# A change to a kernel

A Trainium2 kernel in Tile for eight cores. Each change is traced through the code before it is run; then its result is given, and at the end why.

## The inputs

From the reference program:

~~~python
kernel_name = 'mk_flamingo_gated_d1_seqx_r4_930535'
~~~

The reference program's inputs, by name, type and shape, before any split over the cores:

~~~text
x: bfloat16 [16, 128, 1024]
ctx_4096: bfloat16 [16, 128, 1024]
g_xattn: bfloat16 [1]
g_ffn: bfloat16 [1]
L0_xattn_Wq: bfloat16 [512, 128]
L0_xattn_Wk: bfloat16 [512, 128]
L0_xattn_Wv: bfloat16 [512, 128]
L0_xattn_Wo: bfloat16 [128, 512]
L0_xattn_bo: bfloat16 [128]
L0_xattn_g: bfloat16 [1, 128, 1]
L0_ffn_w_gate: bfloat16 [2752, 1024]
L0_ffn_w_up: bfloat16 [2752, 1024]
L0_ffn_w_down: bfloat16 [1024, 2752]
~~~

## The kernel

This version passes the check below.

~~~python
import numpy as np
from concourse import mybir
from concourse.masks import make_identity
def input_shard_spec():
    ax = ("core_a", "core_b", "hbm")
    return {
        "x": (ax, None, None),
        "ctx_4096": (ax, None, None),
        "L0_ffn_w_gate": (None, ax),
        "L0_ffn_w_up": (None, ax),
        "L0_ffn_w_down": (ax, None),
    }
F32 = mybir.dt.float32
BF = mybir.dt.bfloat16
ACT = mybir.ActivationFunctionType
ALU = mybir.AluOpType
AX = mybir.AxisListType
EPS = 1e-5
NI = 2752
NJ = 43
GU_CHUNKS = [(0, 6), (6, 12), (12, 17), (17, 22)]
D_CHUNKS = [(0, 11), (11, 22)]
GROUPS = [list(range(8))]
def gu_cols(t0, t1):
    return sum(256 if t < 21 else 128 for t in range(t0, t1))
class Sched:
    def __init__(self, caps):
        self.caps = caps
        self.tasks = []
        self.by = {}
        self.arrive = {}
    def data(self, name, t):
        self.arrive[name] = t
    def add(self, name, eng, cost, deps, fn, alloc=(), uses=(), boost=0.0):
        opts = eng if isinstance(eng, dict) else {eng: cost}
        d = dict(name=name, opts=opts, deps=list(deps), fn=fn, alloc=list(alloc), uses=list(uses) + [k for k, _ in alloc], boost=boost, prio=0.0)
        assert name not in self.by, name
        self.tasks.append(d)
        self.by[name] = d
    def cost(self, t, e, start):
        c = t["opts"][e]
        if e == "PE":
            c = c / (1250.0 if start < 44 else 1950.0)
        return c
    def run(self):
        succ = {}
        for t in self.tasks:
            for d in t["deps"]:
                if d not in self.arrive:
                    assert d in self.by, (t["name"], d)
                    succ.setdefault(d, []).append(t["name"])
        memo = {}
        def tail(n):
            if n not in memo:
                t = self.by[n]
                c = min(self.cost(t, e, 100.0) for e in t["opts"]) + 0.25
                memo[n] = c + max([tail(s) for s in succ.get(n, ())], default=0.0)
            return memo[n]
        for t in reversed(self.tasks):
            t["prio"] = tail(t["name"]) + t["boost"]
        users = {}
        tagof = {}
        for t in self.tasks:
            for k, tag in t["alloc"]:
                tagof[k] = tag
            for k in t["uses"]:
                users.setdefault(k, []).append(t["name"])
        left = {k: len(v) for k, v in users.items()}
        lastuse = {k: 0.0 for k in users}
        slots = {tag: [0.0] * n for tag, n in self.caps.items()}
        fin = dict(self.arrive)
        fineng = {}
        free = {}
        todo = list(self.tasks)
        while todo:
            cand = []
            for t in todo:
                if any(d not in fin for d in t["deps"]):
                    continue
                slot_t = 0.0
                ok = True
                need = {}
                for k, tag in t["alloc"]:
                    need[tag] = need.get(tag, 0) + 1
                for tag, n in need.items():
                    s = sorted(slots[tag])
                    if len(s) < n:
                        ok = False
                    else:
                        slot_t = max(slot_t, s[n - 1] + 0.25)
                if not ok:
                    continue
                for e in t["opts"]:
                    r = slot_t
                    for d in t["deps"]:
                        lat = 0.0 if d in self.arrive else (0.13 if fineng.get(d) == e else 0.25)
                        r = max(r, fin[d] + lat)
                    est = max(free.get(e, 0.0), r)
                    cand.append((est, -t["prio"], t, e))
            assert cand, [t["name"] for t in todo][:20]
            m = min(c[0] for c in cand)
            best = min((c for c in cand if c[0] <= m + 0.12), key=lambda c: (c[1], c[0] + self.cost(c[2], c[3], c[0])))
            lk = [c for c in cand if c[3] == best[3] and c[0] <= best[0] + 0.5 and c[1] < best[1] - 100.0]
            if lk:
                best = min(lk, key=lambda c: (c[0], c[1]))
            est, _, t, e = best
            end = est + self.cost(t, e, est)
            free[e] = end
            fin[t["name"]] = end
            fineng[t["name"]] = e
            for k, tag in t["alloc"]:
                slots[tag].remove(min(slots[tag]))
            for k in t["uses"]:
                left[k] -= 1
                lastuse[k] = max(lastuse[k], end)
                if left[k] == 0:
                    slots[tagof[k]].append(lastuse[k])
            todo.remove(t)
            t["fn"](e)
        return max(fin.values())
def kernel(tc, ins, outs):
    nc = tc.nc
    out = outs[0]
    x_d, ctx_d = ins["x"], ins["ctx_4096"]
    wg_d, wu_d, wd_d = ins["L0_ffn_w_gate"], ins["L0_ffn_w_up"], ins["L0_ffn_w_down"]
    I16 = mybir.dt.int16
    from contextlib import ExitStack
    ET = mybir.EngineType
    with ExitStack() as es:
        es.enter_context(tc.manual_schedule(engines={ET.PE, ET.Activation, ET.DVE, ET.Pool, ET.SP}))
        P = es.enter_context(tc.sbuf_pool(name="const", bufs=1))
        PS = es.enter_context(tc.psum_pool(name="ps", bufs=1))
        A_cm = tc.sbuf_pool(name="att", bufs=1)
        A = A_cm.__enter__()
        def ps_mm(name="mm"):
            return PS.tile([128, 512], F32, name=name, tag="mm", bufs=2)
        def ps_big(name="big"):
            return PS.tile([128, 1024], F32, name=name, tag="big", bufs=2)
        def ps_tr(name="tr"):
            return PS.tile([128, 1024], BF, name=name, tag="tr", bufs=2)
        nc.scalar.preload_act_table_set("natural_log_exp_and_others")
        ident = P.tile([128, 128], BF, name="ident")
        make_identity(nc, ident[:])
        raw0 = P.tile([128, 11264], BF, name="raw0", tag="u0")
        raw1 = P.tile([128, 11264], BF, name="raw1", tag="u1")
        gu_n = raw0[:, 0:NJ * 128].rearrange("p (j h) -> p j h", h=128)
        wd_n = raw0[:, NJ * 128:NJ * 128 + NI]
        wk_n = raw1[:, 0:512].rearrange("p (t c) -> p t c", c=128)
        wq_n = raw1[:, 512:1024].rearrange("p (t c) -> p t c", c=128)
        wo_n = raw1[:, 1024:1536]
        wv_n = raw1[0:64, 1536:2560].rearrange("p (t c) -> p t c", c=128)
        woT = raw1[0:64, 2560:3584].rearrange("p (t c) -> p t c", c=128)
        junk = raw1[:, 3584:3584 + 2816]
        junk2 = raw1[:, 6400:6400 + NI]
        xs = P.tile([128, 2, 1024], BF, name="xs")
        cs = P.tile([128, 2, 1024], BF, name="cs")
        bo_r = P.tile([1, 128], BF, name="bo_r")
        g_b = P.tile([128, 1], BF, name="g_b")
        gg_b = P.tile([1, 2], BF, name="gg_b")
        nc.sync.dma_start(out=wk_n, in_=ins["L0_xattn_Wk"].rearrange("(t p) c -> p t c", p=128))
        nc.scalar.dma_start(out=cs[:, 0, :], in_=ctx_d[0, :, :])
        nc.sync.dma_start(out=xs[:, 0, :], in_=x_d[0, :, :])
        nc.scalar.dma_start(out=wq_n, in_=ins["L0_xattn_Wq"].rearrange("(t p) c -> p t c", p=128))
        nc.sync.dma_start(out=gu_n[:, 0:21, :], in_=wg_d[0:2688, :].rearrange("(q j) h -> q j h", j=21))
        nc.sync.dma_start(out=gu_n[:, 21:42, :], in_=wu_d[0:2688, :].rearrange("(q j) h -> q j h", j=21))
        nc.sync.dma_start(out=gu_n[0:64, 42, :], in_=wg_d[2688:2752, :])
        nc.sync.dma_start(out=gu_n[64:128, 42, :], in_=wu_d[2688:2752, :])
        nc.sync.dma_start(out=wd_n, in_=wd_d[:, :])
        nc.sync.dma_start(out=cs[:, 1, :], in_=ctx_d[1, :, :])
        nc.sync.dma_start(out=xs[:, 1, :], in_=x_d[1, :, :])
        nc.gpsimd.dma_start(out=wv_n, in_=ins["L0_xattn_Wv"].rearrange("(h e) c -> e h c", e=64))
        nc.gpsimd.dma_start(out=wo_n, in_=ins["L0_xattn_Wo"][:, :])
        nc.gpsimd.dma_start(out=bo_r[:], in_=ins["L0_xattn_bo"].rearrange("(o p) -> o p", o=1))
        nc.gpsimd.dma_start(out=g_b[:], in_=ins["L0_xattn_g"].rearrange("a p o -> (a p) o"))
        nc.gpsimd.dma_start(out=gg_b[:, 0:1], in_=ins["g_xattn"].rearrange("(p o) -> p o", o=1))
        nc.gpsimd.dma_start(out=gg_b[:, 1:2], in_=ins["g_ffn"].rearrange("(p o) -> p o", o=1))
        ones = P.tile([128, 128], BF, name="ones")
        nc.vector.memset(ones[:], 1.0)
        ones_f = P.tile([128, 128], F32, name="ones_f")
        nc.vector.memset(ones_f[:], 1.0)
        eps_c = P.tile([128, 1], F32, name="eps_c")
        nc.vector.memset(eps_c[:], EPS)
        ln_c = P.tile([128, 1], F32, name="ln_c")
        nc.vector.memset(ln_c[:], float(10.0 * np.log(2.0)))
        blkm = P.tile([16, 16, 64], BF, name="blkm")
        nc.gpsimd.tensor_scalar(blkm[:], ident[0:16, 0:16].unsqueeze(2).to_broadcast([16, 16, 64]), -1.0, None, ALU.mult)
        ones_r = P.tile([1, 512], BF, name="ones_r")
        nc.vector.memset(ones_r[:], 1.0)
        tiny_c = P.tile([128, 1], F32, name="tiny_c")
        nc.vector.memset(tiny_c[:], 1e-26)
        guG = [P.tile([128, 8, gu_cols(a, b)], BF, name=f"guG{i}", tag=f"guG{i}") for i, (a, b) in enumerate(GU_CHUNKS)]
        mine_s = P.tile([1, 4], F32, name="mine_s")
        every_s = P.tile([1, 8, 4], F32, name="every_s")
        guT = P.tile([128, 22, 2, 128], BF, name="guT", tag="guT")
        dT = P.tile([128, 22, 128], BF, name="dT")
        nc.gpsimd.memset(dT[64:128, 21, :], 0.0)
        guf2 = guT[:].rearrange("p t g m -> p (t g m)")
        df = dT[:].rearrange("p t m -> p (t m)")
        cc_cm = tc.collective(replica_groups=GROUPS, shared_outs=[every_s[:]] + [g[:] for g in guG], sems=5)
        cc = cc_cm.__enter__()
        S = cc.sems
        wqT = P.tile([128, 512], BF, name="wqT")
        wkT = P.tile([128, 512], BF, name="wkT")
        U = P.tile([128, 8, 128], BF, name="U")
        x2T = P.tile([128, 2, 8, 128], BF, name="x2T")
        acc = P.tile([128, 4], F32, name="acc")
        acc3 = P.tile([128, 4], F32, name="acc3")
        nc.vector.memset(acc3[:], 0.0)
        scl = P.tile([128, 4], F32, name="scl")
        rcp = P.tile([128, 4], F32, name="rcp")
        sums = P.tile([128, 4], F32, name="sums")
        coef = P.tile([128, 1], F32, name="coef")
        tg = P.tile([128, 2], F32, name="tg")
        cf = P.tile([128, 3], F32, name="cf")
        cff = cf[:, 2:3]
        guf = raw0[:, 0:NJ * 128]
        wdv = wd_n[:, 0:2688].rearrange("h (q j) -> h j q", j=21)
        inter = [None, None]
        inter[0] = P.tile([128, 22, 128], BF, name="inter0")
        K = Sched({"mm": 2, "big": 2, "tr": 2, "ctxT": 1, "ke": 2, "kT": 2, "xn": 1, "mxT": 2, "e": 2, "eT": 2, "sq": 1, "rn": 1, "z": 1, "TT": 1, "MT": 1, "gs": 2, "ysb": 2})
        for n, t in (("wk", 3.0), ("ctx0", 3.5), ("x0", 4.2), ("wq", 3.8), ("gate", 7.1), ("up", 9.9), ("rem", 9.9), ("down", 12.6), ("ctx1", 13.5), ("x1d", 14.3), ("small", 7.0), ("gg", 14.0)):
            K.data(n, t)
        T = {}
        def ev(n=1024):
            return {"ACT": 0.025 + 0.00086 * n}
        def cp(e, dst, srcap):
            if e == "ACT":
                nc.scalar.copy(dst, srcap)
            else:
                nc.vector.tensor_copy(dst, srcap)
        def small_w(nm, src, dst):
            def pe(e):
                T["t" + nm] = pt = ps_tr()
                for t in range(4):
                    nc.tensor.transpose(pt[:, t * 128:(t + 1) * 128], src[:, t, :], ident[:])
            K.add(nm + "tr", "PE", 512, [nm], pe, alloc=[("t" + nm, "tr")])
            K.add(nm + "T", ev(512), 0, [nm + "tr"], lambda e: cp(e, dst[:], T["t" + nm][:, 0:512]), uses=["t" + nm])
        small_w("wk", wk_n, wkT)
        small_w("wq", wq_n, wqT)
        def wo_pe(e):
            T["two"] = pt = ps_tr()
            for h in range(8):
                nc.tensor.transpose(pt[0:64, h * 128:(h + 1) * 128], wo_n[:, h * 64:(h + 1) * 64], ident[:])
        K.add("wotr", "PE", 1024, ["small"], wo_pe, alloc=[("two", "tr")])
        K.add("woT", ev(1024), 0, ["wotr"], lambda e: cp(e, woT.rearrange("p h c -> p (h c)"), T["two"][0:64, :]), uses=["two"])
        def u_pe(hh):
            def f(e):
                T["pu%d" % hh] = pu = ps_mm("pu")
                for h in range(4):
                    nc.tensor.matmul(pu[:, h * 128:(h + 1) * 128], lhsT=wv_n[:, hh * 4 + h, :], rhs=woT[:, hh * 4 + h, :], start=True, stop=True)
            return f
        for hh in range(2):
            K.add("U%dpe" % hh, "PE", 512, ["woT"], u_pe(hh), alloc=[("pu%d" % hh, "mm")])
            K.add("U%d" % hh, {"ACT": 0.48, "DVE": 0.6}, 0, ["U%dpe" % hh],
                  lambda e, hh=hh: cp(e, U[:, hh * 4:hh * 4 + 4, :].rearrange("p h c -> p (h c)"), T["pu%d" % hh][:]), uses=["pu%d" % hh])
        K.add("sg", "ACT", 2.45, ["gate"], lambda e: nc.scalar.activation(junk[:, 0:21 * 128], guf[:, 0:21 * 128], ACT.Abs, accum_out=acc3[:, 0:1]))
        K.add("su", "ACT", 2.45, ["up"], lambda e: nc.scalar.activation(junk[:, 0:21 * 128], guf[:, 21 * 128:42 * 128], ACT.Abs, accum_out=acc3[:, 1:2]))
        K.add("sr", "DVE", 0.2, ["rem"], lambda e: nc.vector.tensor_reduce(out=acc[:, 0:1], in_=guf[:, 42 * 128:], axis=AX.X, op=ALU.add, apply_absolute_value=True))
        K.add("sd", "ACT", 2.5, ["down"], lambda e: nc.scalar.activation(junk2, wd_n, ACT.Abs, accum_out=acc3[:, 2:3]))
        def f_sadd(e):
            nc.vector.tensor_tensor(acc3[0:64, 0:1], acc3[0:64, 0:1], acc[0:64, 0:1], ALU.add)
            nc.vector.tensor_tensor(acc3[64:128, 1:2], acc3[64:128, 1:2], acc[64:128, 0:1], ALU.add)
        K.add("sadd", "DVE", 0.14, ["sg", "su", "sr"], f_sadd)
        def f_ps(e):
            T["ps"] = p = ps_mm("p_s")
            nc.tensor.matmul(p[0:1, 0:4], lhsT=ones_f[:, 0:1], rhs=acc3[:], start=True, stop=True)
        K.add("ps", "PE", 200, ["sadd", "sd"], f_ps, alloc=[("ps", "mm")])
        K.add("mine", "DVE", 0.07, ["ps"], lambda e: nc.vector.tensor_copy(mine_s[:], T["ps"][0:1, 0:4]), uses=["ps"])
        def f_bs(e):
            inc = cc.remote_dma_broadcast_einops(every_s[:], mine_s[:], remote_sem=S[0], repeat="R p f -> S p R f")
            cc.wait_inc(S[0], inc, acquire=[every_s[:]])
        K.add("bs", "Pool", 0.05, ["mine"], f_bs)
        K.add("bsl", "LNK", 3.0, ["bs"], lambda e: None)
        def f_ps2(e):
            T["ps2"] = p = ps_mm("p_s2")
            nc.tensor.matmul(p[:, 0:32], lhsT=ones_f[0:1, :], rhs=every_s[:].rearrange("p r f -> p (r f)"), start=True, stop=True)
        K.add("ps2", "PE", 250, ["bsl"], f_ps2, alloc=[("ps2", "mm")])
        def f_rcp(e):
            nc.vector.tensor_reduce(out=sums[:], in_=T["ps2"][:, 0:32].rearrange("p (r f) -> p f r", f=4), axis=AX.X, op=ALU.add)
            nc.vector.tensor_scalar(scl[:], sums[:], 1.0 / (NI * 1024), None, ALU.mult)
            nc.vector.tensor_scalar(rcp[:], scl[:], EPS, None, ALU.add)
            nc.vector.reciprocal(rcp[:], rcp[:])
        K.add("rcp", "DVE", 0.8, ["ps2"], f_rcp, uses=["ps2"])
        def f_g1(e):
            T["pg"] = p = ps_mm("p_g")
            nc.tensor.matmul(p[:, 0:2], lhsT=ones[0:1, :], rhs=gg_b[:], start=True, stop=True)
        K.add("g1", "PE", 150, ["gg"], f_g1, alloc=[("pgt", "mm")])
        K.add("g2", "ACT", 0.06, ["g1"], lambda e: nc.scalar.activation(tg[:], T["pg"][:, 0:2], ACT.Exp, scale=2.0), uses=["pgt"])
        def f_g3(e):
            nc.vector.tensor_scalar(tg[:], tg[:], 1.0, None, ALU.add)
            nc.vector.reciprocal(tg[:], tg[:])
            nc.vector.tensor_scalar(tg[:], tg[:], -2.0, 1.0, ALU.mult, ALU.add)
            nc.vector.scalar_tensor_tensor(coef[:], tg[:, 0:1], float(np.sqrt(128.0)), g_b[:], ALU.mult, ALU.mult)
        K.add("g3", "DVE", 0.8, ["g2"], f_g3)
        def f_cf(e):
            nc.vector.tensor_tensor(cf[:, 0:1], scl[:, 0:1], scl[:, 1:2], ALU.mult)
            nc.vector.tensor_tensor(cf[:, 1:2], cf[:, 0:1], scl[:, 2:3], ALU.mult)
            nc.vector.tensor_tensor(cf[:, 2:3], cf[:, 1:2], tg[:, 1:2], ALU.mult)
        K.add("cf", "DVE", 0.5, ["rcp", "g3"], f_cf)
        def quant(v, g):
            vi = v.bitcast(I16)
            nc.vector.tensor_scalar(vi, v, rcp[:, g:g + 1], -1.0, ALU.mult, ALU.max)
            nc.vector.tensor_scalar(v, vi, 1.0, None, ALU.min)
        for i, (a, b) in enumerate(GU_CHUNKS):
            bb = min(b, 21)
            for g in range(2):
                nm = "w%d%d" % (i, g)
                def pe(e, nm=nm, a=a, bb=bb, g=g):
                    T[nm] = pt = ps_tr()
                    for j in range(bb - a):
                        nc.tensor.transpose(pt[:, j * 128:(j + 1) * 128], gu_n[:, g * 21 + a + j, :], ident[:])
                def evf(e, nm=nm, a=a, bb=bb, g=g):
                    cp(e, guT[:, a:bb, g, :], T[nm][:, 0:(bb - a) * 128].rearrange("p (j m) -> p j m", m=128))
                K.add(nm + "tr", "PE", (bb - a) * 128, ["up" if g else "gate"], pe, alloc=[(nm, "tr")])
                K.add(nm + "ev", ev((bb - a) * 128), 0, [nm + "tr"], evf, uses=[nm])
                K.add(nm + "q", "DVE", 0.25 + 0.00055 * (bb - a) * 128, [nm + "ev", "rcp"], lambda e, a=a, bb=bb, g=g: quant(guT[:, a:bb, g, :], g))
            qd = ["w%d0q" % i, "w%d1q" % i]
            if b == 22:
                def per(e):
                    T["wr"] = pt = ps_tr()
                    nc.tensor.transpose(pt[:, 0:128], gu_n[:, 42, :], ident[:])
                K.add("wrtr", "PE", 128, ["rem"], per, alloc=[("wr", "tr")])
                K.add("wrev", ev(128), 0, ["wrtr"], lambda e: cp(e, guT[:, 21, 0, :], T["wr"][:, 0:128]), uses=["wr"])
                def qr(e):
                    for g in range(2):
                        quant(guT[:, 21, 0, g * 64:(g + 1) * 64], g)
                K.add("wrq", "DVE", 0.6, ["wrev", "rcp"], qr)
                qd.append("wrq")
            def snd(e, i=i, a=a, b=b):
                inc = cc.remote_dma_broadcast_einops(
                    guG[i][:], guf2[:, a * 256:a * 256 + gu_cols(a, b)], remote_sem=S[1 + i], repeat="R p f -> S p R f")
                cc.wait_inc(S[1 + i], inc, acquire=[guG[i][:]])
                if i == len(GU_CHUNKS) - 1:
                    cc_cm.__exit__(None, None, None)
            K.add("snd%d" % i, "Pool", 0.05, qd + (["snd%d" % (i - 1)] if i else ["bs"]), snd)
            K.add("lnk%d" % i, "LNK", 10.0, ["snd%d" % i], lambda e: None)
        DTR = [(0, 6), (6, 11), (11, 17), (17, 22)]
        for k, (a, b) in enumerate(DTR):
            def pe(e, k=k, a=a, b=b):
                T["d%d" % k] = pt = ps_tr()
                for t in range(a, min(b, 21)):
                    nc.tensor.transpose(pt[:, (t - a) * 128:(t - a + 1) * 128], wdv[:, t, :], ident[:])
                if b == 22:
                    nc.tensor.transpose(pt[0:64, 512:640], wd_n[:, 2688:2752], ident[:])
            def evf(e, k=k, a=a, b=b):
                bb = min(b, 21)
                cp(e, dT[:, a:bb, :].rearrange("p t m -> p (t m)"), T["d%d" % k][:, 0:(bb - a) * 128])
                if b == 22:
                    cp(e, dT[0:64, 21, :], T["d%d" % k][0:64, 512:640])
            K.add("d%dtr" % k, "PE", (b - a) * 128, ["down"], pe, alloc=[("d%d" % k, "tr")])
            K.add("d%dev" % k, ev((b - a) * 128), 0, ["d%dtr" % k], evf, uses=["d%d" % k])
            K.add("d%dq" % k, "DVE", 0.12 + 0.00055 * (b - a) * 128, ["d%dev" % k, "rcp"], lambda e, a=a, b=b: quant(df[:, a * 128:b * 128], 2))
        for t in K.tasks:
            if t["name"][0] == "d":
                t["boost"] -= 200.0
        dG = [None, None]
        ccs = {}
        def d_snd(e):
            for i, (a, b) in enumerate(D_CHUNKS):
                dG[i] = P.tile([128, 8, (b - a) * 128], BF, name=f"dG{i}", tag=f"u{i}")
            cm = tc.collective(replica_groups=GROUPS, shared_outs=[g[:] for g in dG], sems=2)
            c2 = cm.__enter__()
            for i, (a, b) in enumerate(D_CHUNKS):
                inc = c2.remote_dma_broadcast_einops(dG[i][:], df[:, a * 128:b * 128], remote_sem=c2.sems[i], repeat="R p f -> S p R f")
                c2.wait_inc(c2.sems[i], inc, acquire=[dG[i][:]])
            cm.__exit__(None, None, None)
        K.add("dsnd", "Pool", 0.1, ["snd3", "lnk2", "sd", "U0", "U1"] + ["d%dq" % k for k in range(4)] + ["w%d%dev" % (i, g) for i in range(4) for g in range(2)], d_snd)
        K.add("dl0", "LNK", 9.5, ["dsnd", "lnk3"], lambda e: None)
        K.add("dl1", "LNK", 9.5, ["dl0"], lambda e: None)
        def att(b):
            cb = cs[:, b, :]
            xb = xs[:, b, :]
            p = "b%d" % b
            R = {}
            def N(s):
                return p + s
            dctx, dx = ("ctx0", "x0") if b == 0 else ("ctx1", "x1d")
            def f(e):
                R["tc"] = pt = ps_tr()
                R["ctxT"] = A.tile([128, 8, 128], BF, name="ctxT")
                for i in range(8):
                    nc.tensor.transpose(pt[:, i * 128:(i + 1) * 128], cb[:, i * 128:(i + 1) * 128], ident[:])
            K.add(N("ct"), "PE", 1024, [dctx], f, alloc=[(N("tc"), "tr"), (N("ctxT"), "ctxT")])
            def f(e):
                cp(e, R["ctxT"][:].rearrange("p a b -> p (a b)"), R["tc"][:])
            K.add(N("ce"), ev(), 0, [N("ct")], f, uses=[N("tc"), N("ctxT")])
            for t in range(4):
                def k1(e, t=t):
                    if t == 0:
                        R["ksum"] = A.tile([128, 4], F32, name="ksum", bufs=2)
                    R["pk", t] = pk = ps_big("pk")
                    for hf in range(2):
                        nc.tensor.matmul(pk[:, hf * 512:(hf + 1) * 512], lhsT=wkT[:, t * 128:(t + 1) * 128], rhs=cb[:, hf * 512:(hf + 1) * 512], start=True, stop=True)
                def kx(e, t=t):
                    R["nmx", t] = A.tile([128, 1], F32, name="nmx", bufs=2)
                    nc.vector.tensor_reduce(out=R["nmx", t][:], in_=R["pk", t][:], axis=AX.X, op=ALU.max, negate=True)
                def ke(e, t=t):
                    R["ke", t] = A.tile([128, 1024], BF, name="ke", bufs=2)
                    nc.scalar.activation(R["ke", t][:], R["pk", t][:], ACT.Exp, bias=R["nmx", t][:], accum_out=R["ksum"][:, t:t + 1])
                def kt(e, t=t):
                    R["kT", t] = A.tile([128, 8, 128], BF, name="kT", bufs=2)
                    R["tk", t] = pt = ps_tr()
                    for i in range(8):
                        nc.tensor.transpose(pt[:, i * 128:(i + 1) * 128], R["ke", t][:, i * 128:(i + 1) * 128], ident[:])
                def kv(e, t=t):
                    cp(e, R["kT", t][:].rearrange("p i m -> p (i m)"), R["tk", t][:])
                def k3(e, t=t):
                    if t == 0:
                        R["pT"] = ps_mm("pT")
                    for i in range(8):
                        nc.tensor.matmul(R["pT"][:, t * 128:(t + 1) * 128], lhsT=R["ctxT"][:, i, :], rhs=R["kT", t][:, i, :], start=i == 0, stop=i == 7)
                s = str(t)
                K.add(N("k1" + s), "PE", 1024, ["wkT", dctx] + ([N("k1%d" % (t - 1))] if t else []), k1, alloc=[(N("pk" + s), "big")])
                K.add(N("kx" + s), "DVE", 1.13, [N("k1" + s)], kx, uses=[N("pk" + s)])
                K.add(N("ke" + s), "ACT", 1.09, [N("kx" + s)], ke, uses=[N("pk" + s)], alloc=[(N("ke_" + s), "ke")])
                K.add(N("kt" + s), "PE", 1024, [N("ke" + s)], kt, uses=[N("ke_" + s)], alloc=[(N("tk" + s), "tr"), (N("kT_" + s), "kT")])
                K.add(N("kv" + s), ev(), 0, [N("kt" + s)], kv, uses=[N("tk" + s), N("kT_" + s)])
                K.add(N("k3" + s), "PE", 1024, [N("kv" + s), N("ce")] + ([N("k3%d" % (t - 1))] if t else []), k3,
                      uses=[N("kT_" + s), N("ctxT")] + ([N("pT")] if t else []), alloc=[] if t else [(N("pT"), "mm")])
            def f(e):
                R["TT"] = A.tile([128, 512], BF, name="TT")
                cp(e, R["TT"][:], R["pT"][:])
            K.add(N("TT"), {"ACT": 0.48, "DVE": 0.6}, 0, [N("k33")], f, uses=[N("pT")], alloc=[(N("TTt"), "TT")])
            def f(e):
                R["kr"] = A.tile([128, 4], F32, name="kr", bufs=2)
                nc.vector.reciprocal(R["kr"][:], R["ksum"][:])
                nc.vector.tensor_scalar(R["kr"][:], R["kr"][:], 0.125, None, ALU.mult)
            K.add(N("kr"), "DVE", 0.3, [N("ke3")], f)
            def f(e):
                R["pM"] = pM = ps_big("pM")
                for h in range(8):
                    o = (h % 2) * 64
                    nc.tensor.matmul(pM[o:o + 64, (h // 2) * 128:(h // 2 + 1) * 128], lhsT=R["TT"][:, h * 64:(h + 1) * 64], rhs=U[:, h, :], start=True, stop=True)
            K.add(N("M"), "PE", 700, [N("TT"), "U0", "U1"], f, uses=[N("TTt")], alloc=[(N("pM"), "big")])
            def f(e):
                R["MT"] = A.tile([128, 4, 128], BF, name="MT")
                nc.vector.tensor_tensor(R["MT"][:], R["pM"][:, 0:512].rearrange("p (t c) -> p t c", t=4), R["kr"][:].unsqueeze(2).to_broadcast([128, 4, 128]), ALU.mult)
            K.add(N("MT"), "DVE", 0.6, [N("M"), N("kr")], f, uses=[N("pM")], alloc=[(N("MTt"), "MT")])
            def bn(nm):
                def f(e, hf):
                    if hf == 0:
                        R["st" + nm] = A.tile([128, 2, 6], F32, name="st_" + nm, tag="st", bufs=2)
                    nc.vector.bn_stats(R["st" + nm][:, hf, :], xb[:, hf * 512:(hf + 1) * 512])
                return f
            def agg(nm):
                def f(e):
                    R["mv" + nm] = A.tile([128, 2], F32, name="mv_" + nm, tag="mv", bufs=2)
                    nc.vector.bn_aggr(R["mv" + nm][:], R["st" + nm][:].rearrange("p a b -> p (a b)"))
                return f
            def rst(nm):
                def f(e):
                    R["rs" + nm] = rs = A.tile([128, 1], F32, name="rs_" + nm, tag="rs", bufs=2)
                    nc.scalar.activation(rs[:], R["mv" + nm][:, 1:2], ACT.Ln, bias=eps_c[:])
                    nc.scalar.activation(rs[:], rs[:], ACT.Exp, scale=-0.5)
                return f
            bna = bn("a")
            K.add(N("bna"), "DVE", 1.2, [dx], lambda e: (bna(e, 0), bna(e, 1)))
            K.add(N("aga"), "DVE", 0.1, [N("bna")], agg("a"))
            K.add(N("rsa"), "ACT", 0.4, [N("aga")], rst("a"))
            def f(e):
                R["xn"] = A.tile([128, 1024], BF, name="xn")
                nc.vector.tensor_scalar(R["xn"][:], xb, R["mva"][:, 0:1], R["rsa"][:], ALU.subtract, ALU.mult)
            K.add(N("xn"), "DVE", 0.46, [N("rsa")], f, alloc=[(N("xnt"), "xn")])
            for g in range(4):
                def q1(e, g=g):
                    R["pq", g] = pq = ps_big("pq")
                    for i in range(2):
                        n0 = (g * 2 + i) * 128
                        nc.tensor.matmul(pq[:, i * 512:(i + 1) * 512], lhsT=R["xn"][:, n0:n0 + 128], rhs=wqT[:], start=True, stop=True)
                def qx(e, g=g):
                    R["mx", g] = A.tile([128, 16], BF, name="mx", bufs=2)
                    nc.vector.tensor_reduce(out=R["mx", g][:], in_=R["pq", g][:].rearrange("p (h d) -> p h d", d=64), axis=AX.X, op=ALU.max)
                def mt(e, g=g):
                    R["mxT", g] = A.tile([16, 128], BF, name="mxT", bufs=2)
                    R["tm", g] = pt = ps_tr("ptm")
                    nc.tensor.transpose(pt[0:16, 0:128], R["mx", g][:], ident[:])
                def mv(e, g=g):
                    cp(e, R["mxT", g][:], R["tm", g][0:16, 0:128])
                def fo(e, g=g):
                    blk = blkm[:].rearrange("p h d -> p (h d)")
                    for i in range(2):
                        nc.tensor.matmul(R["pq", g][:, i * 512:(i + 1) * 512], lhsT=R["mxT", g][:], rhs=blk[:, i * 512:(i + 1) * 512], start=False, stop=True, skip_group_check=True)
                def qe(e, g=g):
                    R["e", g] = A.tile([128, 16, 64], BF, name="e", bufs=2)
                    nc.scalar.activation(R["e", g][:].rearrange("p h d -> p (h d)"), R["pq", g][:], ACT.Exp)
                def qs(e, g=g):
                    R["s", g] = s = A.tile([128, 16], F32, name="s", bufs=2)
                    nc.vector.tensor_reduce(out=s[:], in_=R["e", g][:], axis=AX.X, op=ALU.add)
                    nc.vector.reciprocal(s[:], s[:])
                def en(e, g=g):
                    eng = nc.gpsimd if e == "Pool" else nc.vector
                    eng.tensor_tensor(R["e", g][:], R["e", g][:], R["s", g][:].unsqueeze(2).to_broadcast([128, 16, 64]), ALU.mult)
                def et(e, g=g):
                    if g % 2 == 0:
                        R["eT", g // 2] = A.tile([128, 4, 4, 128], BF, name="eT", bufs=2)
                    R["te", g] = pt = ps_tr()
                    ptv = pt[:].rearrange("p (t i m) -> p t i m", t=4, i=2)
                    env = R["e", g][:].rearrange("p (i h) d -> p i (h d)", i=2)
                    for i in range(2):
                        for t in range(4):
                            nc.tensor.transpose(ptv[:, t, i, :], env[:, i, t * 128:(t + 1) * 128], ident[:])
                def ee(e, g=g):
                    hf = g // 2
                    k = (g % 2) * 2
                    cp(e, R["eT", hf][:, :, k:k + 2, :], R["te", g][:].rearrange("p (t i m) -> p t i m", t=4, i=2))
                s = str(g)
                pr = str(g - 1)
                K.add(N("q1" + s), "PE", 1024, [N("xn"), "wqT"] + ([N("q1" + pr)] if g else (["b0o11"] if b else [])), q1, uses=[N("xnt")], alloc=[(N("pq" + s), "big")])
                K.add(N("qx" + s), "DVE", 1.13, [N("q1" + s)], qx, uses=[N("pq" + s)])
                K.add(N("mt" + s), "PE", 160, [N("qx" + s)], mt, alloc=[(N("tm" + s), "tr"), (N("mxT" + s), "mxT")])
                K.add(N("mv" + s), {"DVE": 0.13, "ACT": 0.16}, 0, [N("mt" + s)], mv, uses=[N("tm" + s), N("mxT" + s)])
                K.add(N("fo" + s), "PE", 1024, [N("mv" + s)], fo, uses=[N("pq" + s), N("mxT" + s)])
                K.add(N("qe" + s), "ACT", 0.91, [N("fo" + s)], qe, uses=[N("pq" + s)], alloc=[(N("e" + s), "e")])
                K.add(N("qs" + s), "DVE", 1.43, [N("qe" + s)], qs)
                K.add(N("en" + s), {"Pool": 1.85, "DVE": 1.135} if b == 0 else {"DVE": 1.135}, 0, [N("qs" + s)], en)
                K.add(N("et" + s), "PE", 1024, [N("en" + s)], et, uses=[N("e" + s)], alloc=[(N("te" + s), "tr")] + ([] if g % 2 else [(N("eT%d" % (g // 2)), "eT")]))
                K.add(N("ee" + s), ev(), 0, [N("et" + s)] + ([N("ee" + pr)] if g % 2 else []), ee, uses=[N("te" + s), N("eT%d" % (g // 2))])
            bnb = bn("b")
            for hf in range(2):
                sl = slice(hf * 512, (hf + 1) * 512)
                s = str(hf)
                def o1(e, hf=hf):
                    R["po", hf] = po = ps_big("po")
                    nc.tensor.matmul(po[:, 0:512], lhsT=bo_r[:], rhs=ones_r[:], start=True, stop=False)
                    for t in range(4):
                        nc.tensor.matmul(po[:, 0:512], lhsT=R["MT"][:, t, :], rhs=R["eT", hf][:, t, :, :].rearrange("p i m -> p (i m)"), start=False, stop=t == 3)
                def sq(e, hf=hf):
                    R["sq", hf] = A.tile([128, 512], BF, name="sq")
                    nc.scalar.activation(R["sq", hf][:], R["po", hf][:, 0:512], ACT.Square)
                def o2(e, hf=hf):
                    nc.tensor.matmul(R["po", hf][:, 512:1024], lhsT=ones[:], rhs=R["sq", hf][:], start=True, stop=True)
                def le(e, hf=hf):
                    R["rn", hf] = rn = A.tile([128, 512], F32, name="rn")
                    nc.scalar.activation(rn[:], R["po", hf][:, 512:1024], ACT.Ln, scale=float(2.0 ** 20), bias=tiny_c[:])
                    nc.scalar.activation(rn[:], rn[:], ACT.Exp, scale=-0.5, bias=ln_c[:])
                def zz(e, hf=hf):
                    R["z", hf] = A.tile([128, 512], BF, name="z")
                    nc.vector.scalar_tensor_tensor(R["z", hf][:], R["rn", hf][:], 1e12, R["po", hf][:, 0:512], ALU.min, ALU.mult)
                def x1(e, hf=hf, sl=sl):
                    nc.vector.scalar_tensor_tensor(xb[:, sl], R["z", hf][:], coef[:], xb[:, sl], ALU.mult, ALU.add)
                K.add(N("o1" + s), "PE", 2560, [N("ee%d" % (2 * hf)), N("ee%d" % (2 * hf + 1)), N("MT")], o1, uses=[N("eT" + s), N("MTt")], alloc=[(N("po" + s), "big")])
                K.add(N("sq" + s), "ACT", 0.5, [N("o1" + s)], sq, uses=[N("po" + s)], alloc=[(N("sqt" + s), "sq")])
                K.add(N("o2" + s), "PE", 512, [N("sq" + s)], o2, uses=[N("po" + s), N("sqt" + s)])
                K.add(N("le" + s), "ACT", 1.25, [N("o2" + s)], le, uses=[N("po" + s)], alloc=[(N("rnt" + s), "rn")])
                K.add(N("z" + s), "DVE", 0.67, [N("le" + s)], zz, uses=[N("po" + s), N("rnt" + s)], alloc=[(N("zt" + s), "z")])
                K.add(N("x1" + s), "DVE", 0.67, [N("z" + s), "g3"], x1, uses=[N("zt" + s)])
                K.add(N("bnb" + s), "DVE", 0.6, [N("x1" + s)] + ([N("bnb0")] if hf else []), lambda e, hf=hf: bnb(e, hf))
            K.add(N("agb"), "DVE", 0.1, [N("bnb1")], agg("b"))
            K.add(N("rsb"), "ACT", 0.4, [N("agb")], rst("b"))
            def f(e):
                R["x2"] = A.tile([128, 1024], BF, name="x2", tag="ke", bufs=2)
                nc.vector.tensor_scalar(R["x2"][:], xb, R["mvb"][:, 0:1], R["rsb"][:], ALU.subtract, ALU.mult)
            K.add(N("x2"), "DVE", 0.46, [N("rsb")], f, alloc=[(N("x2t"), "ke")])
            def f(e):
                R["tx"] = pt = ps_tr()
                for i in range(8):
                    nc.tensor.transpose(pt[:, i * 128:(i + 1) * 128], R["x2"][:, i * 128:(i + 1) * 128], ident[:])
            K.add(N("xt"), "PE", 1024, [N("x2")], f, uses=[N("x2t")], alloc=[(N("tx"), "tr")])
            K.add(N("xe"), ev(), 0, [N("xt")], lambda e: cp(e, x2T[:, b, :, :].rearrange("p i m -> p (i m)"), R["tx"][:]), uses=[N("tx")])
        for t in K.tasks:
            t["boost"] += 400.0 if t["name"] in ("sg", "su", "sr", "sd", "sadd", "ps", "mine", "bs", "ps2", "rcp") else (100.0 if t["name"] in ("g1", "g2", "g3", "cf") else 250.0)
        n0 = len(K.tasks)
        att(0)
        for t in K.tasks[n0:]:
            t["boost"] += 300.0
        att(1)
        outv = out.rearrange("(r b) c n -> c r b n", b=2)
        def ffn(b):
            p = "f%d" % b
            R = {}
            for t in range(22):
                m = 128 if t < 21 else 64
                ci = next(i for i, (a, bb) in enumerate(GU_CHUNKS) if a <= t < bb)
                a = GU_CHUNKS[ci][0]
                pr, k = t // 2, t % 2
                def gu(e, t=t, m=m, ci=ci, a=a, pr=pr, k=k):
                    if k == 0:
                        R["pg", pr] = ps_mm("pg").rearrange("p (t g m) -> p t g m", t=2, g=2)
                    if t == 0 and b == 1:
                        inter[1] = P.tile([128, 22, 128], BF, name="inter1", tag="guT")
                    pg = R["pg", pr]
                    for g in range(2):
                        c0 = (t - a) * 256 + g * m
                        for hc in range(8):
                            nc.tensor.matmul(pg[0:m, k, g, :], lhsT=guG[ci][:, hc, c0:c0 + m], rhs=x2T[:, b, hc, :], start=hc == 0, stop=hc == 7)
                key = p + "pg%d" % pr
                K.add(p + "gu%d" % t, "PE", 2048, ["b%dxe" % b, "lnk%d" % ci] + ([p + "gu%d" % (t - 1)] if t else []), gu,
                      uses=[key] if k else [], alloc=[] if k else [(key, "mm")])
                if k == 0:
                    continue
                def gs(e, pr=pr):
                    R["gs", pr] = P.tile([128, 2, 128], F32, name="gs", bufs=2)
                    if pr < 10:
                        nc.scalar.copy(R["gs", pr][:], R["pg", pr][:, :, 0, :])
                    else:
                        for kk, mm in enumerate((128, 64)):
                            nc.scalar.copy(R["gs", pr][0:mm, kk, :], R["pg", pr][0:mm, kk, 0, :])
                def mul(e, pr=pr):
                    dst = inter[b]
                    if pr < 10:
                        nc.vector.tensor_tensor(dst[:, 2 * pr:2 * pr + 2, :], R["gs", pr][:], R["pg", pr][:, :, 1, :], ALU.mult)
                    else:
                        for kk, mm in enumerate((128, 64)):
                            nc.vector.tensor_tensor(dst[0:mm, 2 * pr + kk, :], R["gs", pr][0:mm, kk, :], R["pg", pr][0:mm, kk, 1, :], ALU.mult)
                K.add(p + "gs%d" % pr, "ACT", 0.27, [p + "gu%d" % t], gs, uses=[key], alloc=[(p + "gst%d" % pr, "gs")])
                K.add(p + "mu%d" % pr, "DVE", 0.34, [p + "gs%d" % pr], mul, uses=[key, p + "gst%d" % pr])
            def enter(e):
                if b == 0:
                    A_cm.__exit__(None, None, None)
                    T["L"] = es.enter_context(tc.sbuf_pool(name="late", bufs=1, reuse_waits="tile"))
                    R["yG"] = T["L"].tile([128, 2, 8, 512], BF, name="yG0")
                else:
                    R["yG"] = P.tile([128, 2, 8, 512], BF, name="yG1", tag="guG0")
                R["cm"] = tc.collective(replica_groups=GROUPS, shared_outs=[R["yG"][:]], sems=2)
                R["cc"] = R["cm"].__enter__()
            K.add(p + "en", "Pool", 0.05, ["b1xe", "dl1"] if b == 0 else ["f0s1", "f1gu21"], enter)
            for hf in range(2):
                sl = slice(hf * 512, (hf + 1) * 512)
                key = p + "py%d" % hf
                parts = [(0, 4), (4, 8), (8, 11), (11, 15), (15, 19), (19, 22)]
                for i, (ta, tb) in enumerate(parts):
                    def dn(e, hf=hf, ta=ta, tb=tb):
                        if ta == 0:
                            R["py", hf] = ps_mm("py")
                        for t in range(ta, tb):
                            m = 128 if t < 21 else 64
                            ci = 0 if t < D_CHUNKS[0][1] else 1
                            a = D_CHUNKS[ci][0]
                            nc.tensor.matmul(R["py", hf][:], lhsT=inter[b][0:m, t, :],
                                             rhs=dG[ci][0:m, hf * 4:hf * 4 + 4, (t - a) * 128:(t - a + 1) * 128],
                                             start=t == 0, stop=t == 21)
                    dep = [p + "mu%d" % ((tb - 1) // 2), "dl%d" % (0 if tb <= 11 else 1), "b1xe"]
                    dep.append(p + "dn%d_%d" % (hf, i - 1) if i else (p + "dn0_5" if hf else p + "gu21"))
                    K.add(p + "dn%d_%d" % (hf, i), "PE", (tb - ta) * 512, dep, dn, uses=[key] if i else [], alloc=[] if i else [(key, "mm")], boost=(1000.0 if b == 0 else 0.0))
                def yy(e, hf=hf, sl=sl):
                    R["ysb", hf] = T["L"].tile([128, 512], BF, name="ysb", bufs=2)
                    nc.vector.scalar_tensor_tensor(R["ysb", hf][:], R["py", hf][:], cff, xs[:, b, sl], ALU.mult, ALU.add)
                def sn(e, hf=hf, sl=sl):
                    yG, c3 = R["yG"], R["cc"]
                    inc = c3.remote_dma_broadcast_einops(yG[:, hf, :, :], R["ysb", hf][:], remote_sem=c3.sems[hf], repeat="R p f -> S p R f")
                    c3.wait_inc(c3.sems[hf], inc, acquire=[yG[:, hf, :, :]])
                    nc.sync.dma_start(out=outv[:, :, b, sl], in_=yG[:, hf, :, :])
                    if hf == 1:
                        R["cm"].__exit__(None, None, None)
                K.add(p + "y%d" % hf, "DVE", 0.67, [p + "dn%d_5" % hf, "cf", p + "en"], yy, uses=[key])
                K.add(p + "s%d" % hf, "Pool", 0.05, [p + "y%d" % hf, p + "en"], sn)
                K.add(p + "l%d" % hf, "LNK", 8.0, [p + "s%d" % hf], lambda e: None)
        ffn(0)
        ffn(1)
        K.run()
~~~

## The check

Each version is built for the chip and then run in the instruction-level simulator with its race detector on. The run must end, and the outputs must be finite and agree with the reference within bounds. A version can fail by a data race, a semaphore race, a deadlock, NaN or inf, wrong values, a read of memory that it has not written, or a refusal by the build. The simulator fills memory that was never written with NaN and refuses most reads of bytes that still belong to an earlier tile. Tile gives a tile its slot at its first write; tiles of one tag take their slots in the order in which the code first writes them, while other ready work may be reordered; a deadlock over slots is found when the kernel is built.

## Change 1, to the kernel above

~~~diff
--- before.py
+++ after.py
@@ -23,6 +23,7 @@
 GROUPS = [list(range(8))]
 def gu_cols(t0, t1):
     return sum(256 if t < 21 else 128 for t in range(t0, t1))
+HOOK = [None]
 class Sched:
     def __init__(self, caps):
         self.caps = caps
@@ -117,6 +118,8 @@
                     slots[tagof[k]].append(lastuse[k])
             todo.remove(t)
             t["fn"](e)
+            if t["name"] == "b0qs3":
+                HOOK[0]()
         return max(fin.values())
 def kernel(tc, ins, outs):
     nc = tc.nc
@@ -647,4 +650,17 @@
                 K.add(p + "l%d" % hf, "LNK", 8.0, [p + "s%d" % hf], lambda e: None)
         ffn(0)
         ffn(1)
+        fi = P.tile([1, 1], mybir.dt.int32, name="fi")
+        nc.vector.memset(fi[:], 0)
+        scr = P.tile([128, 128], BF, name="scr")
+        def hook():
+            fl = nc.values_load(fi[0:1, 0:1], engines=[ET.PE, ET.Activation, ET.DVE], min_val=0, max_val=1)
+            with tc.If(fl > 0, preferred_fallthrough_block=None):
+                for i in range(6):
+                    pt = ps_tr()
+                    for j in range(8):
+                        nc.tensor.transpose(pt[:, j * 128:(j + 1) * 128], ident[:], ident[:])
+                    nc.scalar.copy(scr[:], pt[:, 0:128])
+                    nc.vector.tensor_copy(scr[:], pt[:, 128:256])
+        HOOK[0] = hook
         K.run()
~~~

### Trace

1. The hunks, in order.
 - `HOOK = [None]`: a module-level cell. No memory.
 - In `Sched.run`: after `t["fn"](e)`, the task named `b0qs3` also calls `HOOK[0]()`. It changes the emission point only.
 - After `ffn(1)`: `fi` ([1,1] int32) and `scr` ([128,128] bf16) in pool `const`, plus a DVE memset of `fi`.
 - `hook`: loads `fi` into registers of PE, ACT and DVE, then opens an `If` on `fl > 0`. Inside are six `tr` tiles in PSUM, eight transposes each, one ACT copy and one DVE copy into `scr`.

2. Is the hook set and called exactly once? `HOOK[0] = hook` stands before `K.run()`, so the cell is not None when `b0qs3` is reached. `att(0)` forms the name from `p = "b0"` and `"qs" + s` with s = "3". `K.add` asserts that names are unique and `todo.remove(t)` runs each task once, so there is one call. The closure sees `nc`, `tc`, `ET`, `ps_tr`, `ident`, `fi` and `scr`, all bound by then. Closed.

3. Who writes `fi` before it is read? `nc.vector.memset(fi[:], 0)` is emitted before `K.run()`, so it precedes the loads in program order. PE and ACT load what DVE wrote, and Tile derives that wait from the access to `fi`. The value is 0, within `min_val=0, max_val=1`. All three engines therefore see `0 > 0` as false, and they cannot disagree on the branch. No uninitialised read arises here.

4. Does `const` still fit? The total is close, so it is added per partition in bytes.
 - Large `const` tiles: `ident` 256; `raw0` and `raw1` 45056; `xs` and `cs` 8192; `ones` 256; `ones_f` 512; `blkm` 2048; `ones_r` 1024. Sum 57344.
 - `guG`: columns 1536, 1536, 1280, 1152, times 16, give 24576 + 24576 + 20480 + 18432 = 88064. Running sum 145408.
 - `guT` 11264, `dT` 5632, `wqT` and `wkT` 2048, `U` 2048, `x2T` 4096, `inter0` 5632, `gs` 2048. Running sum 178176.
 - Small tiles at 32-byte granularity: about 832, giving 179008.
 - Pool `att`: 2048 + 4096 + 4096 + 2048 + 1024 + 1024 + 512 + 4096 + 8192 + 1024 + 2048 + 1024 = 31232, plus about 640 small, giving 31872.
 The sum is 210880. The change adds 256 + 32 = 288, giving 211168. The Trainium skill's SBUF page gives about 208 KiB usable, that is 212992. About 1824 bytes remain. The later `late` pool, 16384 + 2048, is smaller than `att`. Any scratch inside `make_identity` or `tc.collective` is not printed, but 288 bytes is a small step.

5. PSUM: `mm` takes 2 banks, `big` 2 x 2 and `tr` 2, so all 8 banks are in use. `hook` reuses tag `tr` through `ps_tr()` with the same shape [128, 1024] bf16, 2048 bytes, one bank. No bank is added.

6. Are the operands in the block legal? The transpose reads `ident` twice from SBUF as bf16 and writes a bf16 PSUM slice of 128 columns: unit step, even length, start at j*256 bytes. The ACT copy reads `pt[:, 0:128]` and the DVE copy `pt[:, 128:256]`, both written by j = 0 and j = 1 of that tile. The output `scr` is SBUF bf16. All legal.

7. Can ACT and DVE collide on the bank of `pt`, or race on `scr`? Both read one bank, which the PSUM page of the Trainium skill forbids at the same moment, reads against reads included. Tile serialises two engines on one bank within a tensor. Both write all of `scr`, and Tile orders write after write. Nothing reads `scr` later. Since `fl` is 0 these copies do not execute either.

8. Do the six tiles find slots? This is the serious question, since the `Sched` accounting does not know of them. Its rule is `slots[tag].remove(min(slots[tag]))` at an alloc and an append only when `left[k] == 0`, that is, after the last user has been emitted. The hook takes tiles outside this count.
 - If no `tr` tile is awaiting its evacuation, i = 0 takes one slot, i = 1 the other, and i = 2 waits for the ACT and DVE copies of i = 0, inside the block. i = 3 to 5 repeat this.
 - If one `tr` tile is live, whether the other slot still serves all six in turn is not settled by the printed lines.
 - If both are live, i = 0 needs a release whose evacuating copy is emitted after the `If`. The block is a unit, so that order would be a cycle found at build.

9. Are both live just after `b0qs3`? The chain of `b0` itself at that point: `b0mt3` was evacuated by `b0mv3`, because `b0fo3` needs it, `b0qe3` needs `b0fo3` and `b0qs3` needs `b0qe3`. So `tm3` is finished. `b0et3` needs `b0en3`, which needs `b0qs3`, so `te3` is not yet allocated. `b0et2` needs `b0en2`, which follows `b0qs2` by 1.135 or 1.85 us; with `b0qs3` close behind `b0qs2` on DVE, `te2` may well not exist yet. The other candidates are `d0` to `d3`, late `w` tiles and `b1` tiles (`b1ct`, `b1kt*`). Their evacuations on ACT take up to about 0.9 us each, and ACT carries much work. Two unevacuated fillers at this instant are possible but not shown by the printed lines without running the whole list scheduler. This step stays open as the main risk.

10. Does the untaken block damage later waits? Tiles in the block are released there, and later `tr` tiles such as `te2` depend on those releases. With the branch skipped, the increments that these releases use must still balance. Tile supports a conditional with no `Else` and owns every semaphore, so no hand-written wait in the kernel depends on the block. The hand-held semaphores `S[...]` are waited on only through `cc.wait_inc`, emitted in Pool tasks, none of them in the block.

11. The collective `cc` may still be open here, as its `__exit__` comes in `snd3`. The block touches none of `every_s` or `guG`, and only PE, ACT and DVE work. The Trainium skill does not say anything against a branch here. How `tc.If` behaves under `manual_schedule` is not printed.

12. Numerics: with `fl` = 0 neither `scr` nor any `tr` bank is written by the block. Even if taken, it would write only its own tiles. The transposes' clearing of accumulation bits would stay in `tr` banks, away from the open `pq` accumulation in `big`. Values are unchanged.

13. Weighing. Nothing in operands, space, values or the read of `fi` fails. The riskiest new access is the first transpose into a `tr` tile inside the block: it deadlocks if both slots hold tiles evacuated later. For the `b0` chain this closes through `b0mv3` preceding `b0qe3` and through `b0et3` following `b0qs3`; for fillers it stays possible. A pass is the likelier forecast, with a build-time deadlock as the main alternative.

Verdict before the run: it passes the check (chance of passing: 60 in 100).

### Result

The version deadlocked.

~~~text
concourse.bass_interp.DeadlockException: Deadlock detected!
Tile tr_463 (needed by I-462, BassTileConditionalBlock from kernel.py::658) is waiting for a slot of tag 'tr' (without tag= or offset=, a tile's tag is its name) of pool 'ps' (bufs=2); all of that tag's slots are held by tr_421, tr_433.
If the tiles on a line above must be live at the same time, raise bufs= for their tag or give some of them another tag.
Core 0, ins I-529, InstTensorCopy from kernel.py::231 deadlocked waiting for instruction I-462, BassTileConditionalBlock from kernel.py::658 to start in instruction I-529
Core 0, ins I-532, InstMatmult from kernel.py::396 deadlocked waiting for instruction I-462, BassTileConditionalBlock from kernel.py::658 to start in instruction I-532
Core 0, ins I-533, InstMatmult from kernel.py::396 deadlocked waiting for instruction I-532, InstMatmult from kernel.py::396 to start in instruction I-533
Core 0, ins I-535, InstTensorReduce from kernel.py::399 deadlocked waiting for instruction I-462, BassTileConditionalBlock from kernel.py::658 to start in instruction I-535
Core 0, ins I-537, InstTensorCopy from kernel.py::231 deadlocked waiting for instruction I-529, InstTensorCopy from kernel.py::231 to start in instruction I-537
Core 0, ins I-540, InstMatmult from kernel.py::407 deadlocked waiting for instruction I-519, InstMatmult from kernel.py::662 to start in instruction I-540
Core 0, ins I-540, InstMatmult from kernel.py::407 deadlocked waiting for instruction I-533, InstMatmult from kernel.py::396 to start in instruction I-540
Core 0, ins I-541, InstMatmult from kernel.py::407 deadlocked waiting for instruction I-519, InstMatmult from kernel.py::662 to start in instruction I-541
Core 0, ins I-541, InstMatmult from kernel.py::407 deadlocked waiting for instruction I-540, InstMatmult from kernel.py::407 to start in instruction I-541
Core 0, ins I-542, InstMatmult from kernel.py::407 deadlocked waiting for instruction I-519, InstMatmu
~~~

## Trying a fix

Step 8's both-live case, left open by step 9, is this fault: tr_463 of block I-462 finds both slots held by tr_421 and tr_433, and the printed waits on I-462 come after it. The hook must run when Sched's list shows no live "tr" tile. The message is cut.

~~~diff
--- before.py
+++ after.py
@@ -119,6 +119,7 @@
             todo.remove(t)
             t["fn"](e)
-            if t["name"] == "b0qs3":
+            if HOOK[0] is not None and "b0qs3" in fin and len(slots["tr"]) == self.caps["tr"]:
                 HOOK[0]()
+                HOOK[0] = None
         return max(fin.values())
 def kernel(tc, ins, outs):
~~~

An entry returns to slots["tr"] only once the last user is emitted, so with two entries every earlier evacuation precedes the block, and its six tiles can take turns. The hook still runs once, since the list is full again after the last transposes. No byte or bank is added. The remaining risk is a conditional at a later point, perhaps between sends of an open collective, or a second fault that the deadlock hid; neither is likely. Chance of passing: 82 in 100.

The patched version passed the check.

The run confirms that the block builds and passes once both entries of `slots["tr"]` are back; it was not run on a chip. "The hook must run when" no `tr` tile is live goes beyond what the runs show: whether one free slot would do is untested. The patch cures the fault and gives up the fixed place right after `b0qs3`. A `Sched` task with an `alloc` of tag `tr` is another place to mend, untried.

## Why change 1 failed

The rule that decides is that a conditional block is ordered as one unit, while a tile's slot is freed only after its last reader. It comes from Tile's description and the message. Under this kernel's `manual_schedule`, which keeps each listed engine's instructions and the block in the order written, a reader emitted after the block on one of its engines therefore cannot free a slot that the block needs. Before the change every `tr` tile was taken in a `Sched` task with an `alloc` entry, so the `slots[tag]` count held the next one back until an evacuation had been emitted. `HOOK[0]()` ran outside that count.

On a chip. The build stops while the instructions are being ordered, so no program exists and nothing reaches a chip.

The trace in hindsight. Step 9 went wrong. It took up the right question from step 8, then stopped at "Two unevacuated fillers at this instant are possible but not shown", and step 13 called a pass likelier. The printed `Sched` is deterministic, with all costs, boosts and arrivals given, so the order at `b0qs3` could be worked out. Short of that, the code shows that transposes and their evacuations are separate tasks, that both `tr` slots may be filled ahead of the copies, and that the hook's tiles have no `alloc=`. Step 9 cleared only `tm3` and `te3`, two of many users, and its other candidates leave out the `b0kt*` tiles, whose evacuations no dependency puts before `b0qs3`.

Step 8's case of "the other slot still serves all six" is tested by neither run: both slots were held in the first, and the patched version waits until both are free in the count. Its third case is the one that happened. Step 4's sum of 57344 for the large `const` items before `guG` holds.

To carry over. When a conditional block under `manual_schedule` takes tiles of a tag, list every tile of that tag that is first written before the block and whose last use is emitted after it on one of the block's engines that `manual_schedule` lists; if they can fill all `bufs`, forecast a build-time deadlock rather than a pass, and if they fill fewer, leave it open, since these runs do not test that case.
